# A change to a kernel

A Trainium2 kernel in Tile. Each change is traced through the code before it is run; then its result is given, and at the end why.

## The inputs

From the reference program:

~~~python
kernel_name = 'mk_adj_resnorm_d4_adj_64_10cda7'
~~~

The reference program's inputs, by name, type and shape:

~~~text
x: float32 [4096, 64]
adj: float32 [4096, 4096]
L0_gnn_weight: float32 [4, 64, 64]
L1_gnn_W_gat: float32 [64, 64]
L1_gnn_a_gat: float32 [128, 1]
L1_gnn_w_ih_e: float32 [192, 128]
L1_gnn_w_hh_e: float32 [192, 64]
L1_gnn_b_ih_e: float32 [192]
L1_gnn_b_hh_e: float32 [192]
L1_gnn_w_ih_n: float32 [192, 64]
L1_gnn_w_hh_n: float32 [192, 64]
L1_gnn_b_ih_n: float32 [192]
L1_gnn_b_hh_n: float32 [192]
L2_gnn_weight: float32 [64, 64]
L2_gnn_bias: float32 [64]
L3_gnn_weight: float32 [64, 64]
L3_gnn_bias: float32 [64]
~~~

## The kernel

This version passes the check below. Parts that the changes do not touch are left out, as marked.

~~~python
import math
from contextlib import ExitStack
import concourse.bass as bass
import concourse.tile as tile
from concourse import mybir
from concourse.masks import make_identity
from concourse._compat import with_exitstack
F32 = mybir.dt.float32
F32R = mybir.dt.float32r
BF16 = mybir.dt.bfloat16
U16 = mybir.dt.uint16
MASK = mybir.dt.float8e4
# ... lines 13 to 15 left out
PSUM = bass.MemoryType.PSUM
# ... lines 17 to 41 left out
def gnn4_kernel(
# ... lines 43 to 46 left out
    w_cheb: bass.AP,
    w_gat: bass.AP,
    a_gat: bass.AP,
# ... lines 50 to 57 left out
    w_dec: bass.AP,
    b_dec: bass.AP,
    w_hyp: bass.AP,
    b_hyp: bass.AP,
    out: bass.AP,
):
    nc = tc.nc
    P = 128
    N, F = x.shape
    NB = N // P
    GB = 4
    GW = GB * P
    NG = NB // GB
    CB = 4
    NCH = NB // CB
    H3 = 3 * F
    const = ctx.enter_context(tc.tile_pool(name="const", bufs=1))
    keep = ctx.enter_context(tc.tile_pool(name="keep", bufs=1))
    sm = ctx.enter_context(tc.tile_pool(name="sm", bufs=2))
    dram = ctx.enter_context(tc.tile_pool(name="dram", bufs=1, space=DRAM))
    def gcols(g):
        return slice(g * GW, (g + 1) * GW)
    staying = ctx.enter_context(ExitStack())
    staying_p = staying.enter_context(tc.tile_pool(name="staying", bufs=2, side="right"))
    front = ctx.enter_context(ExitStack())
    front_p = front.enter_context(tc.tile_pool(name="front", bufs=1, side="right"))
    going = ctx.enter_context(ExitStack())
    going_p = going.enter_context(tc.tile_pool(name="going", bufs=2))
    five = (going_p, going_p, staying_p, staying_p, front_p)
    places = []
    def row_tile(name):
        places.append(name)
        return five[(len(places) - 1) % 5].tile([P, GB, CB * P], F32, name=name, tag="raw")
    def load_raw(g, c):
        raw = row_tile("raw")
# ... lines 93 to 101 stand in the diff
    nc.vector.tensor_copy(identb, ident)
    not_ident = const.tile([P, P], F32, name="not_ident")
    nc.vector.tensor_scalar(not_ident, ident, -1.0, 1.0, ALU.mult, ALU.add)
    neg_inf = const.tile([P, 1], F32, name="neg_inf")
    nc.vector.memset(neg_inf, NEG_INF)
    one_col = const.tile([P, 1], F32, name="one_col")
    nc.vector.memset(one_col, 1.0)
    pair = const.tile([P, F], F32, name="pair")
    nc.vector.tensor_tensor(pair, ident[:, 0:F], ident[:, F:P], ALU.add)
    HP = P // 2
    QG = 4
    follow = const.tile([P, HP], BF16, name="follow")
    with tc.tile_pool(name="tri", bufs=1) as tri_p:
        tri = tri_p.tile([P, P], F32, name="tri")
        nc.vector.memset(tri, 1.0)
        nc.gpsimd.affine_select(
            out=tri, in_=tri, pattern=[[-1, P]], compare_op=ALU.is_gt, fill=0.0, base=0, channel_multiplier=1
        )
        lower, upper = slice(0, HP), slice(HP, P)
        nc.vector.scalar_tensor_tensor(
            follow[lower, :], ident[lower, lower], -float(MAX_NEIGH), tri[lower, lower], ALU.mult, ALU.add
        )
        nc.vector.tensor_scalar(tri[upper, :], tri[upper, :], -1.0, 1.0, ALU.mult, ALU.add)
        nc.vector.scalar_tensor_tensor(
            follow[upper, :], ident[upper, upper], float(MAX_NEIGH), tri[upper, upper], ALU.mult, ALU.add
        )
    nat_a = keep.tile([P, NB, F], F32, name="nat_a")
    tr_a = keep.tile([P, N], F32, name="tr_a")
    tr_x = tr_a[:, 0 : N // 2].rearrange("p (m n) -> p m n", n=P)
    def parts_tile(name):
        return keep.tile([P, NB, 2 * F], F32, name=name, tag="parts")
    before = parts_tile("before").rearrange("p b f -> p (b f)").rearrange("p (q k i) -> p q k i", q=2, k=CB)
    now = {}
    diag = keep.tile([P, NB], F32, name="diag")
    deg = keep.tile([P, NB], F32, name="deg")
    n2 = keep.tile([P, NB], F32, name="n2")
    no_negative = keep.tile([1, 1], mybir.dt.int32, name="no_negative")
# ... lines 139 to 169 stand in the diff
        nc.gpsimd.memset(t[:, :, F - 1], 1.0)
        nc.scalar.copy(t[:, :, 0 : F - 1], nat_a[:, gblocks(g), 0 : F - 1])
    def turn_pairs(pool, g):
        t = ones_in[g]
        ps = pool.tile([P, GB // 2, P], F32, name="post", tag="post")
        for m in range(GB // 2):
            in_order(nc.tensor.transpose(ps[:, m, :], t[:, 2 * m : 2 * m + 2, :].rearrange("p b f -> p (b f)"), ident))
        nc.scalar.copy(tr_x[:, g * GB // 2 : (g + 1) * GB // 2, :], ps)
    def split(g, src, w, sp_hi, sp_mid, sp_lo):
        gs, src = gblocks(g), src[:, :, 0:w]
        rest = sm.tile([P, GB, F], F32, name="sp_rest", tag="t0")[:, :, 0:w]
        nc.vector.tensor_copy(sp_hi[:, gs, 0:w], src)
        nc.vector.tensor_tensor(rest, src, sp_hi[:, gs, 0:w], ALU.subtract)
        nc.vector.tensor_copy(sp_mid[:, gs, 0:w], rest)
        nc.vector.tensor_tensor(rest, rest, sp_mid[:, gs, 0:w], ALU.subtract)
        nc.vector.tensor_copy(sp_lo[:, gs, 0:w], rest)
    def split_two(src, two):
        w = src.shape[2]
        high, rest = two[:, :, 0:w], two[:, :, F : F + w]
        nc.vector.tensor_copy(high.bitcast(F32R), src)
        nc.vector.tensor_tensor(rest.bitcast(F32R), src, high, ALU.subtract)
    def over_rows(t, n=F):
        return t.unsqueeze(2).to_broadcast([P, GB, n])
    def layernorm(dst, y, by_ln=False, by_scale=False):
# ... lines 194 to 212 left out
        if by_scale:
            nc.vector.scalar_tensor_tensor(s, mv[:, :, 0], -1.0, r, ALU.mult, ALU.mult)
            for b in range(GB):
                nc.scalar.activation(dst[:, b, :], y[:, b, :], AF.Identity, bias=s[:, b : b + 1], scale=r[:, b : b + 1])
            return
        nc.vector.tensor_tensor(dst, y, over_rows(mv[:, :, 0]), ALU.subtract)
        nc.vector.tensor_tensor(dst, dst, over_rows(r), ALU.mult)
    def layernorm_steps(dst, y, by_ln):
# ... lines 221 to 235 left out
        def normed():
            r = sm.tile([P, GB], F32, name="ln_r")
            nc.vector.reciprocal(r, s)
            nc.vector.tensor_tensor(r, ve, r, ALU.mult)
            nc.vector.tensor_tensor(s, s, r, ALU.add)
            nc.vector.reciprocal(r, s)
            nc.vector.tensor_scalar_mul(r, r, 2.0)
            nc.vector.tensor_tensor(dst, y, over_rows(mv[:, :, 0]), ALU.subtract)
            nc.vector.tensor_tensor(dst, dst, over_rows(r), ALU.mult)
        return spread_of, root, normed
    def centre(g):
        gs = gblocks(g)
        mean = sm.tile([P, GB], F32, name="mean")
        nc.vector.tensor_reduce(mean, nat_a[:, gs, 0:F], AX.X, ALU.add)
        nc.vector.tensor_scalar_mul(mean, mean, -1.0 / F)
        nc.vector.tensor_tensor(nat_a[:, gs, 0:F], nat_a[:, gs, 0:F], over_rows(mean), ALU.add)
    wg = const.tile([F, F], F32, name="wg")
    wd = const.tile([P, F], F32, name="wd")
    wh = const.tile([F, F], F32, name="wh")
# ... lines 255 to 271 stand in the diff
    whh_e = const.tile([P, GC + 4], F32, name="whh_e")
    whh_n = const.tile([P, GC], F32, name="whh_n")
    wq_signed = const.tile([P, 2, H3], F32, name="wq_signed")
    def attention_weights(wp, wps):
        HQ = H3 // 2
        raws = {
            name: wp.tile([HQ, 2, F], F32, name=f"raw_{name}") for name in ("ihp", "ihm", "ihn", "hhe", "hhn")
        }
        rows = {name: wp.tile([F + 1, H3], F32, name=f"row_{name}") for name in ("hhe", "hhn")}
        states = {name: wp.tile([P, GC + 4], F32, name=f"state_{name}") for name in ("hhe", "hhn")}
        twice = wp.tile([P, P], F32, name="twice")
        acol = wp.tile([F, 2], F32, name="acol")
        wih_n = wp.tile([F, H3], F32, name="wih_n")
# ... lines 285 to 299 stand in the diff
            lambda: [load_raw_weights("ihn", w_ih_n, 0), load_raw_weights("hhe", w_hh_e, 0)],
            lambda: [load_raw_weights("hhn", w_hh_n, 0), load_rest()],
            lambda: load_biases("hhe", b_ih_e, b_hh_e),
            lambda: load_biases("hhn", b_ih_n, b_hh_n),
        ]
        def turned(name):
            ps = wps.tile([F, H3], F32, name=f"turned_{name}", tag="post")
            for t in range(2):
                in_order(nc.tensor.transpose(ps[:, t * HQ : (t + 1) * HQ], raws[name][:, t, :], ident[0:HQ, 0:HQ]))
            return ps
        def leave_out(w):
            in_order(nc.vector.tensor_scalar(w[:, 0 : F - 1], w[:, 0 : F - 1], w[:, F - 1 : F], None, ALU.subtract))
            in_order(nc.vector.memset(w[:, F - 1 : F], 0.0))
        def first_input(name, dst):
            ps = turned(name)
            for q in range(2):
                nc.scalar.copy(dst[q * F : (q + 1) * F, 0:H3], ps)
        def second_input():
            nc.scalar.copy(wih_n, turned("ihn"))
        def both_halves():
            nc.gpsimd.memset(twice, 0.0)
            for q in range(2):
                nc.vector.tensor_copy(twice[0:F, q * F : (q + 1) * F], ident[0:F, 0:F])
                nc.vector.memset(twice[F : F + 1, (q + 1) * F - 1 : (q + 1) * F], 1.0)
        def leave(name):
            for t in range(2):
                leave_out(raws[name][:, t, :])
        def state_turned(name):
            ps, dst = turned(name), states[name]
            in_order(nc.scalar.copy(dst[0:F, F:H3], ps[:, 0 : 2 * F]))
            in_order(nc.scalar.copy(dst[0:F, 0:F], ps[:, 2 * F : H3]))
        def state(name, to):
            dst = states[name]
            row = rows[name][F : F + 1, :]
            in_order(nc.vector.tensor_tensor(dst[F : F + 1, F:H3], dst[F : F + 1, F:H3], row[:, 0 : 2 * F], ALU.add))
            in_order(nc.vector.tensor_copy(dst[F : F + 1, 0:F], row[:, 2 * F : H3]))
            in_order(nc.vector.tensor_scalar_mul(dst[:, 0:F], dst[:, 0:F], 0.5))
        def state_twice(name, to):
            w, dst = to.shape[1], states[name]
            ps = wps.tile([P, w], F32, name=f"state_ps_{name}", tag="post")
            in_order(nc.tensor.matmul(ps, lhsT=twice, rhs=dst[:, 0:w], start=True, stop=True))
            in_order(nc.scalar.copy(to, ps))
        def turned_gat():
            ps = wps.tile([F, F], F32, name="wgt_ps", tag="post")
            in_order(nc.tensor.transpose(ps, wg, ident[0:F, 0:F]))
            nc.scalar.copy(wgt, ps)
        def gat_and_cell():
            ps = wps.tile([F, H3], F32, name="wq_ps", tag="post")
            in_order(nc.tensor.matmul(ps, lhsT=wgt, rhs=wih_n, start=True, stop=True))
            for q in range(2):
                nc.scalar.copy(wq_signed[q * F : (q + 1) * F, q, :], ps)
            leave_out(wgt)
        def score_weights():
            ps = wps.tile([F, 2], F32, name="wa_ps", tag="post")
            in_order(nc.tensor.matmul(ps, lhsT=wgt, rhs=acol, start=True, stop=True))
# ... lines 355 to 359 left out
            for q in range(2):
                half = slice(q * F, (q + 1) * F)
                nc.vector.tensor_copy(wih_pp[half, H3 : H3 + 2], wa_two[:, 0, :])
                nc.vector.tensor_copy(wih_mm[half, H3 : H3 + 2], wa_two[:, 1, :])
            nc.vector.tensor_copy(wih_pp[0:F, H3 + 2 : H3 + 3], ident[0:F, F - 1 : F])
            nc.vector.tensor_copy(wih_mm[0:F, H3 + 3 : H3 + 4], ident[0:F, F - 1 : F])
        return loads, [
# ... lines 367 to 373 left out
        at = pool.tile([P, CB, GW], F32, name="at1", tag=tag)
        nc.sync.dma_start(at, adj_t[g][:, c * CB : (c + 1) * CB, :])
        return at
    def keep_mask(queue, mask, g, c):
        queue.dma_start(mask_t[g][:, c * CB : (c + 1) * CB, :].bitcast(F32), mask.bitcast(F32))
# ... lines 379 to 381 left out
    third_rows = sum(([NG - 1 - i, i] for i in range(NG // 2)), [])
    last_row = third_rows[-1]
    def normed_third(g, t_h, ps_p):
        gs = gblocks(g)
        o = ps_p.tile([P, GB, P], F32, name="post", tag="post")
        for b in range(GB):
            nc.tensor.transpose(o[:, b, :], t_h[:, cols(b)], ident)
        y = sm.tile([P, GB, F], F32, name="y0", tag="y")
        nc.vector.tensor_tensor(y, o[:, :, 0:F], nat_a[:, gs, :], ALU.add)
        nc.vector.tensor_tensor(y, o[:, :, F:P], y, ALU.add)
        layernorm(nat_a[:, gs, 0:F], y)
        centre(g)
        split_two(nat_a[:, gs, 0 : F - 1], now["parts"][:, gs, :])
    with tc.tile_pool(name="acc", bufs=1) as acc_p, tc.tile_pool(
        name="cols0", bufs=4
    ) as cols_p, tc.tile_pool(name="kept0", bufs=1) as kept_p, tc.tile_pool(name="diag0", bufs=2) as diag_p, tc.tile_pool(
        name="ps_t0", bufs=3, space=PSUM
    ) as ps_t, tc.tile_pool(name="ps_a0", bufs=1, space=PSUM) as ps_a, tc.tile_pool(
        name="ps_p0", bufs=2, space=PSUM
    ) as ps_p:
# ... lines 402 to 417 stand in the diff
            for t in t_w:
                nc.gpsimd.memset(t, 0.0)
        def halves(ps, k, rhs, jb, first, last):
            q = jb % 2
            in_order(nc.tensor.matmul(
                ps[q * F : (q + 1) * F, :], lhsT=cheb_n[:, jb, k, :], rhs=rhs,
                start=first, stop=last, skip_group_check=True,
            ))
        def both(ps, k, rhs, jb, first, last):
            in_order(nc.tensor.matmul(ps, lhsT=cheb_n[:, jb, k : k + 2, :], rhs=rhs, start=first, stop=last))
        def out_of(ps, name):
            t = acc_p.tile([P, GW], F32, name=name, tag=name if name == "t_h" else "tcol", bufs=2)
            nc.scalar.copy(t, ps)
            return t
        def new_post(w=F):
            return ps_p.tile([P, GB, w], F32, name="post", tag="post")
        def twice_into(to, t, g):
            if g > NG // 2:
                o = new_post(P)
                for b in range(GB):
                    in_order(nc.tensor.transpose(o[:, b, :], t[:, cols(b)], ident))
                ways = (o[:, :, 0:F], o[:, :, F:P])
            else:
                o = new_post()
                for b in range(GB):
                    in_order(nc.tensor.matmul(o[:, b, :], lhsT=t[:, cols(b)], rhs=pair, start=True, stop=True))
# ... lines 444 to 446 left out
        dpart = acc_p.tile([P, NG, NCH, GB], F32, name="dpart")
        lows = acc_p.tile([P, NG * NCH], F32, name="lows")
# ... lines 449 to 451 left out
        def after_first(g, t_h, w_ps, diag_at):
            gs = gblocks(g)
            d_ps = ps_a.tile([P, GW], F32, name="d_ps")
            t_d = acc_p.tile([P, GW], F32, name="t_d", tag="tcol", bufs=2)
            if g:
                in_order(nc.vector.tensor_tensor(t_h[0:F, :], w_ps[0:F, :], t_h[0:F, :], ALU.add))
                nc.scalar.copy(t_w[g % 2][F:P, :], w_ps[F:P, :])
            def first():
                twice_into(cheb_n[:, gs, 1, :], t_h, g)
            def on_diagonal():
                for k in range(CB):
                    halves(d_ps, 1, diag_at[:, k, :], g * GB + k, k < 2, k >= 2)
                if g:
                    in_order(nc.vector.tensor_tensor(t_d, d_ps, t_w[g % 2], ALU.add))
                else:
                    nc.scalar.copy(t_d, d_ps)
            def second():
                twice_into(cheb_n[:, gs, 2, :], t_d, g)
            def taken_off():
                nc.gpsimd.tensor_tensor(nat_a[:, gs, :], nat_a[:, gs, :], cheb_n[:, gs, 1, :], ALU.subtract)
            return [first, on_diagonal, second, taken_off]
# ... lines 473 to 480 stand in the diff
                aside[n].insert(1, lambda g=NG - 2 - n: turned_x(g))
# ... lines 482 to 487 stand in the diff
        for g in range(NG):
            h_ps = ps_a.tile([P, GW], F32, name="h_ps")
            w_ps = ps_a.tile([P, GW], F32, name="w_ps") if g else None
            row = {}
            for c in reversed(range(NCH)):
                raw = first_raw.pop() if first_raw else load_raw(g, c)
                if g == NG - 1 and 4 <= c < g:
                    at = kept_p.tile([P, CB, GW], F32, name="at", tag="at") if c == g - 1 else before[:, c - 4]
                else:
                    at = (diag_p if c == g else cols_p).tile([P, CB, GW], F32, name="at", tag="at")
                for k in range(CB):
                    jb = c * CB + k
                    tp = ps_t.tile([P, GW], F32, name="tp", tag="tp")
                    for b in range(GB):
                        in_order(nc.tensor.transpose(tp[:, cols(b)], raw[:, b, cols(k)], ident))
                        if g * GB + b == jb:
                            scrap = sm.tile([P, P], F32, name="scrap")
                            in_order(nc.vector.scalar_tensor_tensor(
                                scrap, raw[:, b, cols(k)], 1.0, ident, ALU.mult, ALU.mult,
                                accum_out=diag[:, jb : jb + 1],
                            ))
                    nc.scalar.copy(at[:, k, :], tp)
# ... lines 510 to 513 left out
                def tile_before(h_ps=h_ps, w_ps=w_ps, c=c, at=at, g=g, row=row):
                    for k in range(CB):
# ... lines 516 to 518 left out
                        else:
                            halves(h_ps, 0, at[:, k, :], jb, c == NCH - 1 and k < 2, c == g and k >= CB - 2)
# ... lines 521 to 525 left out
                if aside:
                    for work in aside.pop(0):
# ... lines 528 to 530 left out
                n = g * NCH + c
                in_order(nc.vector.tensor_reduce(lows[:, n : n + 1], raw.rearrange("p b j -> p (b j)"), AX.X, ALU.min))
                if g == NG - 1 or (g == NG - 2 and c == g):
# ... lines 534 to 543 left out
        low_ps = ps_p.tile([1, 1], F32, name="low_ps", tag="post")
# ... lines 545 to 549 left out
            at = free.tile([P, CB, GW], F32, name="at", tag="at" if free in (cols_p, kept_p) else "raw") if free else row_tile("at")
            nc.sync.dma_start(at, adj_t[g][:, c * CB : (c + 1) * CB, :])
            return at
        def after_second(g, ps):
            gs = gblocks(g)
            t_v = out_of(ps, "t_v")
            o = new_post(P)
            for b in range(GB):
                nc.tensor.transpose(o[:, b, :], t_v[:, cols(b)], ident)
            to = cheb_n[:, gs, 2, :]
            nc.vector.scalar_tensor_tensor(to, o[:, :, 0:F], 2.0, to, ALU.mult, ALU.add)
            nc.vector.tensor_tensor(nat_a[:, gs, :], o[:, :, F:P], nat_a[:, gs, :], ALU.add)
        held = {}
        def third_sums(g, ps):
            if g == last_row:
                nc.scalar.copy(sum_last, ps)
# ... lines 566 to 576 left out
        for g in reversed(range(NG - 1)):
            ps = ps_a.tile([P, GW], F32, name="pass2", tag=("h_ps", "w_ps")[g % 2])
            for c in reversed(range(g + 1, NCH)):
                at = load0(g, c)
                for k in range(CB):
                    both(ps, 1, at[:, k, :], c * CB + k, c == NCH - 1 and k == 0, c == g + 1 and k == CB - 1)
# ... lines 583 to 588 left out
        for g in range(NG):
            nc.vector.tensor_reduce(
                deg[:, gblocks(g)], dpart[:, g, :, :].rearrange("p c b -> p b c"), AX.X, ALU.add
# ... lines 592 to 594 left out
        for m, g in enumerate(third_rows):
            ps = ps_a.tile([P, GW], F32, name="pass3", tag=("h_ps", "w_ps")[m % 2])
            row = list(reversed(range(g + 1)))
# ... lines 598 to 616 left out
        with_at = [load1(pool, NG - 1, c, "raw") for c, pool in enumerate((staying_p, staying_p, front_p))]
# ... lines 618 to 622 left out
    tr_c = tr_x
    nat_b = tr_a[:, N // 2 : N].rearrange("p (b f) -> p b f", b=NB)
    middle = ctx.enter_context(ExitStack())
    late = middle.enter_context(tc.tile_pool(name="late", bufs=1))
    sup_two, over_two = [late.tile([P, NB, 2 * F], BF16, name=name) for name in ("sup_two", "over_two")]
    sup_lo, over_lo = [late.tile([P, NB, F], BF16, name=name) for name in ("sup_lo", "over_lo")]
    turns_of = [list(range(NG - QG, NG)), list(range(NG - QG))]
    def load2(to, groups, c):
        bs = slice(c * CB, (c + 1) * CB)
        further = slice(c * CB + 1, (c + 1) * CB + 1)
        for q, g in enumerate(groups):
            nc.sync.dma_start(to[q][0:HP, :, :], mask_t[g][HP:P, bs, :])
            nc.sync.dma_start(to[q][HP:P, :, :], mask_t[g][0:HP, further, :])
        for q, g in enumerate(groups):
            nc.sync.dma_start(to[QG + q], mask_t[g][:, bs, :])
# ... lines 638 to 645 left out
        for at in with_at[:2] for n in range(QG)
# ... lines 647 to 649 left out
    def group_end(g, Q, nb, tl, sums, a_t, wq, by_ln=False):
# ... lines 651 to 659 left out
        xg = nat_a[:, gblocks(g), 0:F]
        got = {}
        def blocks(h):
            return [slice(b, b + nb) for b in range(2 * h, 2 * h + 2, nb)]
        def new(ps_p):
            return ps_p.tile([P, nb, GW], F32, name="post", tag="post")
        def gates(ps_p, h, whh, w, pairs):
            for bs in blocks(h):
                got[bs.start] = ps = new(ps_p)
                for i in range(nb):
                    b = bs.start + i
                    half = slice(b % 2 * F, b % 2 * F + F)
                    in_order(nc.tensor.matmul(
                        ps[:, i, 0:w], lhsT=tr_x[half, (g * GB + b) // 2, :], rhs=whh[half, :],
                        start=True, stop=(not pairs)
                    ))
                for i in range(nb):
                    b = bs.start + i
                    for m, (t, wt) in enumerate(pairs):
                        in_order(nc.tensor.matmul(
                            ps[:, i, F:w], lhsT=t[:, cols(b)], rhs=wt, start=False, stop=(m == len(pairs) - 1)
                        ))
        def edge_gates(ps_p, h):
            gates(ps_p, h, whh_e, GC + 4, sums)
        def edge_tanh(ps_p, h):
            for bs in blocks(h):
                nc.scalar.activation(rz[:, bs, :], got[bs.start][:, :, F:H3], AF.Tanh, scale=0.5)
        def edge_rest(ps_p, h):
            for bs in blocks(h):
                ps = got.pop(bs.start)
                nc.vector.tensor_copy(e[:, bs, :], ps[:, :, GC : GC + 4])
                nc.vector.scalar_tensor_tensor(n[:, bs, :], rz[:, bs, 0:F], 1.0, ps[:, :, 0:F], ALU.add, ALU.mult)
                nc.vector.tensor_tensor(n[:, bs, :], n[:, bs, :], ps[:, :, H3:GC], ALU.add)
        def node_gates(ps_p, h):
            gates(ps_p, h, whh_n, GC, ())
        def node_sum(ps_p, h):
            for bs in blocks(h):
                nc.vector.tensor_tensor(gin[:, bs, :], gin[:, bs, :], got[bs.start][:, :, F:GC], ALU.add)
        def node_tanh(ps_p, h):
            hs = slice(2 * h, 2 * h + 2)
            nc.scalar.activation(rz[:, hs, :], gin[:, hs, 0 : 2 * F], AF.Tanh, scale=0.5)
        def node_rest(ps_p, h):
            for bs in blocks(h):
                ps = got.pop(bs.start)
                nc.vector.scalar_tensor_tensor(n[:, bs, :], rz[:, bs, 0:F], 1.0, ps[:, :, 0:F], ALU.add, ALU.mult)
            hs = slice(2 * h, 2 * h + 2)
# ... lines 706 to 708 left out
        def new_state(dst):
            nc.vector.tensor_tensor(dst, xg, n, ALU.subtract)
            nc.vector.scalar_tensor_tensor(dst, rz[:, :, F : 2 * F], 1.0, dst, ALU.add, ALU.mult)
            nc.vector.scalar_tensor_tensor(dst, dst, 0.5, n, ALU.mult, ALU.add)
        def scores(ps_p):
# ... lines 714 to 718 left out
            nc.vector.tensor_scalar(has, has, 1.0, -NEG_INF, ALU.subtract, ALU.mult)
# ... lines 720 to 726 left out
            for q in range(Q):
                nc.vector.tensor_tensor(s[:, :, q], s[:, :, q], top, ALU.subtract)
# ... lines 729 to 748 left out
        def gathered(ps_p, h):
            for bs in blocks(h):
                got[bs.start] = ps = new(ps_p)
                for i in range(nb):
                    in_order(nc.tensor.matmul(
                        ps[:, i, 0 : Q * H3], lhsT=a_t[:, cols(bs.start + i)], rhs=wq[:, 0:Q, :], start=True, stop=True
                    ))
        def shared(ps_p, h):
            for bs in blocks(h):
                ps = got.pop(bs.start)
                for i in range(nb):
                    b = bs.start + i
# ... lines 761 to 767 left out
        def summed(ps_p):
            got["y"] = y = sm.tile([P, GB, F], F32, name="y1", tag="y")
            nc.vector.tensor_tensor(edge, edge, node, ALU.add)
            for b in range(GB):
                jb = g * GB + b
                nc.vector.scalar_tensor_tensor(
                    y[:, b, :], edge[:, b, :], diag[:, jb : jb + 1], nat_a[:, jb, 0:F], ALU.mult, ALU.add
                )
        def normed(part):
            def step(ps_p):
                if part == 0:
                    got["norm"] = layernorm_steps(nat_b[:, gblocks(g), :], got["y"], by_ln)
# ... lines 780 to 782 left out
        def decay_parts(ps_p):
            split(g, nat_b[:, gblocks(g), :], F, sup_two[:, :, 0:F], sup_two[:, :, F : 2 * F], sup_lo)
            nc.vector.tensor_tensor(
                nat_b[:, gblocks(g), :], nat_b[:, gblocks(g), :], bd.unsqueeze(1).to_broadcast([P, GB, F]), ALU.add
            )
        def decay_copies(ps_p):
            for there, here in ((over_two, sup_two), (over_lo, sup_lo)):
                for q in range(2):
                    nc.gpsimd.dma_start(
                        there[(1 - q) * HP : (2 - q) * HP, gblocks(g), :], here[q * HP : (q + 1) * HP, gblocks(g), :]
# ... lines 793 to 816 left out
    def attention(signed, cols_p, sg, tl, ps_a, ps_p):
# ... lines 818 to 820 left out
        there = {n: at for n, at in enumerate(with_at)}
        def load(n):
# ... lines 823 to 838 left out
        def masks(n):
            g, c = order[n]
            load(n)
            at = there[n]
            if c == g:
                whole_mask(n)
                for k in range(CB):
                    in_order(nc.vector.tensor_tensor(at[:, k, cols(k)], at[:, k, cols(k)], not_ident, ALU.mult))
# ... lines 847 to 862 left out
        def wide(ps, two, c):
            for k in range(CB):
                jb = c * CB + k
                for q in range(Q):
                    in_order(nc.tensor.matmul(
                        ps[q], lhsT=parts[:, jb, :].bitcast(F32R), rhs=two[q][:, k, :].bitcast(F32R),
                        start=(jb == 0), stop=(jb == NB - 1),
                    ))
        def weighed(ps, of, c):
            for k in range(CB):
                for q in range(2) if signed else (k % 2,):
                    in_order(nc.tensor.matmul(
                        ps[q * F : (q + 1) * F, :], lhsT=nat_a[:, c * CB + k, 0:F],
                        rhs=of[q if signed else 0][:, k, :],
                        start=(c == 0 and k < 3 - Q), stop=(c == NCH - 1 and k >= CB - 3 + Q), skip_group_check=True,
# ... lines 878 to 884 left out
        order = [(g, c) for g in reversed(range(NG)) for c in range(NCH)]
        lead = 0 if signed else 2
        if not signed:
            for n in range(5):
                load(n)
        ahead = [masks(n) for n in range(lead)]
        steps = [nothing, nothing, lambda ps_p: put_ones(last_row), lambda ps_p: turn_pairs(ps_p, last_row)]
        for n, (g, c) in enumerate(order):
            if n == 0:
                normed_third(last_row, sum_last, ps_p)
            if not signed:
                load(n + 4)
                if n + 5 < len(order) - 3:
                    load(n + 5)
# ... lines 899 to 903 left out
            two, of = ahead.pop(0)
            work = [
                lambda: wide(wide_ps, two, c),
                lambda: weighed(a_ps, of, c),
            ]
            if c % 2 and c < NCH - 1:
# ... lines 910 to 916 left out
            if (g, c) == (0, 4):
                load2(first_masks, turns_of[0], NCH - 1)
            if c == NCH - 1:
                w_t = [tl.tile([P, GW], F32, name=f"p_t{q}") for q in range(Q)] if g else last_p
                a_t = tl.tile([P, GW], F32, name="a_t") if g else last_a
                nc.scalar.copy(w_t[0], wide_ps[0])
                if signed:
                    nc.vector.tensor_copy(w_t[1], wide_ps[1])
                nc.scalar.copy(a_t, a_ps)
# ... lines 926 to 930 left out
    for signed in (False, True):
        with cmp.Else() if signed else tc.If(all_positive > 0) as block:
            cmp = block
            with tc.tile_pool(name="cols1", bufs=3 if not signed else 2) as cols_p, tc.tile_pool(name="sign1", bufs=1) as sg, tc.tile_pool(
                name="tail1", bufs=1
            ) as tl, tc.tile_pool(name="ps_a1", bufs=1 if signed else 2, space=PSUM) as ps_a, tc.tile_pool(
# ... lines 937 to 941 left out
    nat_c = some[:, N // 2 : N].rearrange("p (b f) -> p b f", b=NB)
    tr_o = some[:, 0 : N // 4].bitcast(BF16).rearrange("p (m n) -> p m n", n=P)
    inside = const.tile([P, NB], F32, name="inside")
    rabs = const.tile([P, NB], F32, name="rabs")
    left = {}
    def prepare(two):
        bs = slice(two[0] * GB, (two[1] + 1) * GB)
        c, r = inside[:, bs], rabs[:, bs]
        nc.vector.tensor_scalar(c, n2[:, bs], -1.0, 1.0, ALU.mult, ALU.add)
# ... lines 951 to 953 left out
        nc.vector.tensor_tensor(
            nat_c[:, bs, 0 : F - 1], nat_a[:, bs, 0 : F - 1], r.unsqueeze(2).to_broadcast([P, 2 * GB, F - 1]), ALU.mult
        )
        nc.vector.scalar_tensor_tensor(nat_c[:, bs, F - 1], n2[:, bs], 1.0, r, ALU.add, ALU.mult)
        for g in two:
            left[g] = sides = sm.tile([P, GB, F], F32, name="sides", tag="o_sb")
            nc.gpsimd.memset(sides, 0.0)
            nc.vector.tensor_scalar(sides[:, :, 0], inside[:, gblocks(g)], 0.0, None, ALU.is_ge)
            nc.vector.tensor_scalar(sides[:, :, 1], inside[:, gblocks(g)], 0.0, None, ALU.is_lt)
    def turn_prepared(ps_p, g):
        ps = ps_p.tile([P, 2 * GB // 2, P], F32, name="post", tag="post")
        ms = slice(g * GB // 2, (g + 1) * GB // 2)
        for n, t in enumerate((nat_c[:, gblocks(g), :], left.pop(g))):
            for m in range(GB // 2):
                two = t[:, 2 * m : 2 * m + 2, :].rearrange("p b f -> p (b f)")
                nc.tensor.transpose(ps[:, n * GB // 2 + m, :], two, ident)
        nc.vector.tensor_copy(tr_c[:, ms, :], ps[:, 0 : GB // 2, :])
        nc.scalar.copy(tr_o[:, ms, :], ps[:, GB // 2 : GB, :])
    def constants3():
        to_right = const.tile([P, 2, P], F32, name="to_right", tag="whh_n")
        to_other = const.tile([P, 2, P], BF16, name="to_other", tag="wih_mm")
        spread = const.tile([P, F + 1], F32, name="spread", tag="whh_e")
        wh_x = const.tile([P, 2, F], F32, name="wh_x", tag="wih_pp")
        w = sm.tile([P, F], F32, name="w_right", tag="scrap")
        not_last = sm.tile([P, 1], F32, name="not_last", tag="low")
        nc.vector.tensor_scalar(not_last, pair[:, F - 1 : F], -1.0, 1.0, ALU.mult, ALU.add)
        nc.vector.tensor_scalar(w[:, 0 : F - 1], pair[:, 0 : F - 1], 1.0, -4.0 * SCALE, ALU.add, ALU.mult)
        nc.vector.tensor_scalar(w[:, 0 : F - 1], w[:, 0 : F - 1], not_last, None, ALU.mult)
        nc.vector.tensor_scalar_mul(w[:, F - 1 : F], pair[:, F - 1 : F], SCALE)
# ... lines 983 to 985 left out
        for q in range(2):
            half = slice(q * F, (q + 1) * F)
            two = slice(q * F, q * F + 2)
            for c in range(2):
                nc.vector.tensor_copy(to_right[half, q, c * F : (c + 1) * F], w[half, :])
                for n in range(2):
                    k = q * F + 1 - n
                    nc.vector.tensor_scalar_mul(
                        to_other[two, q, c * F + n : c * F + n + 1], ident[two, k : k + 1], OPPOSITE
                    )
        nc.vector.tensor_copy(spread[:, 0 : F - 1], pair[:, 0 : F - 1])
        nc.vector.tensor_scalar(spread[:, F - 1 : F], pair[:, F - 1 : F], -1.0, None, ALU.add)
        nc.vector.tensor_copy(spread[:, F : F + 1], pair[:, F - 1 : F])
        return to_right, to_other, spread, wh_x
    decayed = {}
    def ends(two):
        bs = slice(two[0] * GB, (two[1] + 1) * GB)
        x2 = nat_a[:, bs, 0:F]
# ... lines 1004 to 1008 left out
        def over_all(t):
            return t.unsqueeze(2).to_broadcast([P, 2 * GB, F])
        def summed(ps_p):
            o = ps_p.tile([P, GB, 2 * F], F32, name="post", tag="post")
            for b in range(GB):
                for q, g in enumerate(two):
                    nc.tensor.matmul(
                        o[:, b, q * F : (q + 1) * F], lhsT=decayed[g][:, cols(b)], rhs=wd, start=True, stop=True
                    )
            halves = "p (q b) f -> p q b f"
            nc.vector.tensor_tensor(
                x2.rearrange(halves, q=2), o.rearrange("p b (q f) -> p q b f", q=2),
                nat_b[:, bs, :].rearrange(halves, q=2), ALU.add,
# ... lines 1022 to 1030 left out
        def rest(ps_p):
# ... lines 1032 to 1036 left out
            nc.vector.tensor_tensor(x2, x2, over_all(mv[:, :, 0]), ALU.subtract)
            nc.vector.tensor_tensor(x2, x2, over_all(r), ALU.mult)
            nc.vector.scalar_tensor_tensor(s, mv[:, :, 1], float(F), r, ALU.mult, ALU.mult)
            nc.vector.tensor_tensor(n2[:, bs], s, r, ALU.mult)
            nc.vector.tensor_reduce(ve, x2, AX.X, ALU.add)
            nc.vector.tensor_scalar_mul(ve, ve, 1.0 / F)
            nc.vector.tensor_tensor(x2, x2, over_all(ve), ALU.subtract)
        return [summed, roots, rest, lambda ps_p: prepare(two)] + [
            lambda ps_p, g=g: turn_prepared(ps_p, g) for g in two
        ]
    with tc.tile_pool(name="mask2", bufs=3) as mk_p, tc.tile_pool(name="wt2", bufs=3) as wt_p, tc.tile_pool(
        name="ps_c2", bufs=1, space=PSUM
    ) as ps_c, tc.tile_pool(name="ps_a2", bufs=1, space=PSUM) as ps_a, tc.tile_pool(
        name="ps_p2", bufs=2, space=PSUM
    ) as ps_p:
        def masks2():
            return [mk_p.tile([P, CB, GW], MASK, name=f"m{n}") for n in range(2 * QG)]
        def gather_two(jb, half, a, wt, acc):
            for r in range(2):
                rows = slice(r * HP, (r + 1) * HP)
                in_order(nc.tensor.matmul(
                    acc[2 * a + r], lhsT=(sup_two if r == half else over_two)[rows, jb, :],
                    rhs=wt[half][a][rows, :].bitcast(BF16),
                    start=(jb == NB - 1 and half == 1), stop=(jb == 0 and half == 0), skip_group_check=True,
                ))
        def gather_lo(jb, half, wt, acc):
            for q in range(QG):
                a, r = divmod(q, 2)
                rows = slice(r * HP, (r + 1) * HP)
                to = (a + r) % 2 * F
                in_order(nc.tensor.matmul(
                    acc[q][to : to + F, :], lhsT=(sup_lo if r == half else over_lo)[rows, jb, :],
                    rhs=wt[half][a][rows, :].bitcast(BF16), start=False, stop=False, skip_group_check=True,
# ... lines 1070 to 1073 left out
        for turn, groups in enumerate(turns_of):
# ... lines 1075 to 1078 left out
            if turn == 0:
                chunks = {NCH - 1: (first_masks[QG:], first_masks[:QG])}
                chunks[NCH - 2] = load2(masks2(), groups, NCH - 2)
            else:
                chunks = {NCH - 1: load2(masks2(), groups, NCH - 1)}
            for h in reversed(range(2 * NB)):
                jb, odd = divmod(h, 2)
                c, k = divmod(jb, CB)
                if odd:
                    wt = [[wt_p.tile([P, GW], U16, name=f"wt{half}{a}") for a in range(2)] for half in range(2)]
                    if k == CB - 2 and c > 0 and c - 1 not in chunks:
                        chunks[c - 1] = load2(masks2(), groups, c - 1)
                for a in range(2):
                    for r in range(2):
                        in_order(nc.tensor.matmul(
                            cnt[a][r * HP : (r + 1) * HP, :], lhsT=follow, rhs=chunks[c][odd][2 * a + r][:, k, :],
                            start=(h == 2 * NB - 1), stop=True, skip_group_check=True,
# ... lines 1096 to 1100 left out
                for work in [gathers.pop(0) for _ in range(min(len(gathers), 4 if odd else 2))]:
# ... lines 1102 to 1104 left out
                two = [
                    lambda half=half, a=a, jb=jb, wt=wt, acc=acc: gather_two(jb, half, a, wt, acc)
                    for half in (1, 0) for a in range(2)
                ]
                lo = [lambda half=half, jb=jb, wt=wt, acc=acc: gather_lo(jb, half, wt, acc) for half in (1, 0)]
                gathers += lo + two if jb == 0 else two + lo
                if jb == 0:
                    def copies(ps_p, acc=acc, groups=groups):
                        for q, g in enumerate(groups):
                            decayed[g] = three.tile([P, GW], F32, name=f"sums{q}")
# ... lines 1115 to 1127 left out
    with tc.tile_pool(name="o3", bufs=1) as op, tc.tile_pool(name="cols3", bufs=3) as cols_p, tc.tile_pool(
        name="w3", bufs=4
    ) as wp3, tc.tile_pool(name="el3", bufs=3) as el, tc.tile_pool(name="f3", bufs=2) as fp, tc.tile_pool(
        name="r3", bufs=2
    ) as rp, tc.tile_pool(name="ps_v3", bufs=2, space=PSUM) as ps_v, tc.tile_pool(
        name="ps_a3", bufs=2, space=PSUM
    ) as ps_a, tc.tile_pool(name="ps_p3", bufs=2, space=PSUM) as ps_p:
# ... lines 1135 to 1137 left out
        kappa = op.tile([P, 2, NB], F32, name="kappa")
        rvs = [op.tile([P, GW], F32, name=f"rv{q}") for q in range(2)]
        ros = [op.tile([P, GW], BF16, name=f"ro{q}") for q in range(2)]
        def right(i):
            q = seq.index(i) % 2
            for to, w, t in ((rvs[q], to_right, tr_c), (ros[q], to_other, tr_o)):
                ps = ps_p.tile([P, GW], F32, name="post", tag="post")
                for b in range(GB):
                    nc.tensor.matmul(
                        ps[:, cols(b)], lhsT=w[:, b % 2, :], rhs=t[:, (i * GB + b) // 2, :], start=True, stop=True
                    )
                nc.scalar.copy(to, ps)
            return rvs[q], ros[q]
        seq = turns_of[0] + turns_of[1]
        tiles = [(i, j) for n, i in enumerate(seq) for j in seq[n:]]
        NT = len(tiles)
        own, mirrored = {}, {}
        nc.gpsimd.memset(tb[F:P, gcols(seq[0])], 0.0)
        for g in seq[1:]:
            nc.vector.memset(tb[0:F, gcols(g)], 0.0)
# ... lines 1158 to 1167 left out
        def columns(n):
            i, j = tiles[n // 2]
            return slice(2 * P if i == j and n % 2 else 0, GW)
        rights, sums, fs = {}, {}, {}
        vs, ws, rts = {}, {}, {}
        NU = 2 * NT
        def product(n):
# ... lines 1175 to 1179 left out
            for k in range(HB):
                jb = j * CB + (n % 2) * HB + k
                half = slice(jb % 2 * F, jb % 2 * F + F)
                in_order(nc.tensor.matmul(
                    vs[n][:, k, cs], lhsT=tr_c[half, jb // 2, :], rhs=rights[i][0][half, cs], start=True, stop=True
# ... lines 1185 to 1191 left out
        def opposite(n):
# ... lines 1193 to 1196 left out
            for k in range(HB):
                jb = j * CB + (n % 2) * HB + k
                half = slice(jb % 2 * F, jb % 2 * F + F)
                in_order(nc.tensor.matmul(
                    vs[n][:, k, cs], lhsT=tr_o[half, jb // 2, :], rhs=rights[i][1][half, cs],
# ... lines 1202 to 1207 left out
        def turn(n):
# ... lines 1209 to 1211 left out
            if i == j:
                tp = ps_p.tile([P, GW], F32, name="post", tag="post")
                for k in range(HB):
                    for b in range(HB):
                        nc.tensor.transpose(tp[:, cols(HB * k + b)], fs[t][:, b, cols(HB + k)], ident)
# ... lines 1217 to 1219 left out
            for b in (HB * h, HB * h + 1):
                tp = ps_p.tile([P, GW], F32, name="post", tag="post")
                for k in range(CB):
                    nc.tensor.transpose(tp[:, cols(k)], fs[t][:, k, cols(b)], ident)
# ... lines 1224 to 1226 left out
        def gather(t, h, tm):
            if t is not None:
                i, j = tiles[t]
                if i == j and h == 0:
                    sums[i] = ps_a.tile([P, GW], F32, name="sums_ps")
                bank = sums[i]
            else:
                bank = sums[seq[-1]]
            for k in (HB * h, HB * h + 1):
# ... lines 1236 to 1240 left out
                if tm is not None:
                    above, below = tiles[tm]
                    if k == 0 and above != seq[0]:
                        in_order(nc.tensor.matmul(
                            bank[F:P, :], lhsT=ident[:, F:P], rhs=tb[:, gcols(below)],
# ... lines 1246 to 1252 left out
            if tm is not None and h:
                to = tb[F:P, gcols(tiles[tm][1])]
                work.append(lambda: nc.scalar.copy(to, bank[F:P, :]))
            if t is not None and h and tiles[t][1] == seq[-1]:
                g = tiles[t][0]
                work.append(lambda: nc.scalar.copy(tb[0:F, gcols(g)], bank[0:F, :]))
                seam.extend(finals(g))
            return work
        def factors(ps_p):
            t = sm.tile([P, NB], F32, name="plus")
# ... lines 1263 to 1270 left out
        def weights(ps_p):
            ps = ps_p.tile([P, GW], F32, name="post", tag="post")
# ... lines 1273 to 1275 left out
            ps = ps_p.tile([P, GW], F32, name="post", tag="post")
            nc.tensor.matmul(ps[:, 0:F], lhsT=t, rhs=wh, start=True, stop=True)
            nc.vector.tensor_copy(spread_w, ps[:, 0:F])
            for q in range(2):
                half = slice(q * F, (q + 1) * F)
# ... lines 1281 to 1288 left out
                ps = ps_p.tile([P, GB, F + 1], F32, name="post", tag="post")
# ... lines 1290 to 1297 left out
                o = ps_p.tile([P, GB, 2, F], F32, name="post", tag="post")
# ... lines 1299 to 1345 left out
        while n < NU + 2 or turns or gathers:
# ... lines 1347 to 1361 left out
            if n >= 2 and n - 2 < NU:
# ... lines 1363 to 1372 left out
                before = t - 1 if t and tiles[t - 1][0] != tiles[t - 1][1] else None
# ... lines 1374 to 1400 left out
        before, last = seam[:-6], seam[-5:]
# ... lines 1402 to 1445 left out
~~~

## The check

Each version is built for the chip and then run in the instruction-level simulator with its race detector on. The run must end, and the outputs must be finite and agree with the reference within bounds. A version can fail by a data race, a semaphore race, a deadlock, NaN or inf, wrong values, a read of memory that it has not written, or a refusal by the build. The simulator fills memory that was never written with NaN and refuses most reads of bytes that still belong to an earlier tile. Tile gives a tile its slot at its first write; tiles of one tag take their slots in the order in which the code first writes them, while other ready work may be reordered; a deadlock over slots is found when the kernel is built.

## Change 1, to the kernel above

~~~diff
--- before.py
+++ after.py
@@ -93,9 +93,6 @@
         nc.sync.dma_start(raw, adj[gcols(g), c * CB * P : (c + 1) * CB * P].rearrange("(b p) j -> p b j", p=P))
         return raw
     first_raw = [load_raw(0, NCH - 1)]
-    w_poly = const.tile([F, 4, F], F32, name="w_poly")
-    for k in reversed(range(4)):
-        nc.sync.dma_start(w_poly[:, 3 - k, :], w_cheb[k, :, :])
     ident = const.tile([P, P], F32, name="ident")
     make_identity(nc, ident)
     identb = const.tile([P, P], BF16, name="identb")
@@ -139,31 +136,28 @@
     adj_t = [dram.tile([P, NB, GW], F32, name=f"adj_t{g}") for g in range(NG)]
     mask_t = [dram.tile([P, NB + 1, GW], MASK, name=f"mask_t{g}") for g in range(NG)]
     none_t = const.tile([HP, GW], MASK, name="none_t")
-    for g in reversed(range(NG)):
-        nc.scalar.dma_start(
+    cheb, w_poly = [before[:, q, 0, 0 : 4 * F].rearrange("p (k f) -> p k f", k=4) for q in range(2)]
+    def load_x(queue, g):
+        return queue.dma_start(
             nat_a[:, g * GB : (g + 1) * GB, :], x[g * GW : (g + 1) * GW, :].rearrange("(b p) f -> p b f", p=P)
         )
+    for g in reversed(range(NG // 2, NG)):
+        load_x(nc.scalar, g)
+    for q in range(2):
+        nc.gpsimd.dma_start(cheb[q * F : (q + 1) * F, :, :], w_cheb.rearrange("k i o -> i k o"))
+    for g in reversed(range(NG // 2)):
+        load_x(nc.gpsimd, g)
     def constant_fills():
         nc.gpsimd.memset(none_t, 0.0)
     def masks_behind():
         for g in range(NG):
-            nc.gpsimd.dma_start(mask_t[g][0:HP, NB, :], none_t)
+            in_order(nc.gpsimd.dma_start(mask_t[g][0:HP, NB, :], none_t))
     def in_order(ins):
         return tc.keep_in_program_order(ins)
     def cols(b):
         return slice(b * P, (b + 1) * P)
     def gblocks(g):
         return slice(g * GB, (g + 1) * GB)
-    def to_columns(pool, dst, src, w, copy):
-        ps = pool.tile([P, GW], F32, name="post", tag="post")
-        for b in range(GB):
-            in_order(nc.tensor.transpose(ps[0:w, cols(b)], src[:, b, :], ident))
-        copy(dst, ps[0:w, :])
-    def to_rows(pool, src, w):
-        ps = pool.tile([P, GB, w], F32, name="post", tag="post")
-        for b in range(GB):
-            nc.tensor.transpose(ps[:, b, :], src[:, cols(b)], ident[0:w, 0:w])
-        return ps
     ones_in = {}
     def put_ones(g):
         ones_in[g] = t = sm.tile([P, GB, F], F32, name="with_ones")
@@ -255,17 +249,19 @@
     bd = const.tile([P, F], F32, name="bd")
     bh = const.tile([P, F], F32, name="bh")
     def poly_weights():
-        in_order(nc.vector.tensor_tensor(w_poly[:, 2, :], w_poly[:, 2, :], w_poly[:, 0, :], ALU.subtract))
-        in_order(nc.vector.tensor_tensor(w_poly[:, 3, :], w_poly[:, 3, :], ident[0:F, 0:F], ALU.add))
+        in_order(nc.vector.tensor_copy(w_poly[:, 0, :], cheb[:, 3, :]))
+        in_order(nc.vector.tensor_copy(w_poly[:, 1, :], cheb[:, 2, :]))
+        in_order(nc.vector.tensor_tensor(w_poly[:, 2, :], cheb[:, 1, :], cheb[:, 3, :], ALU.subtract))
+        in_order(nc.vector.tensor_tensor(w_poly[:, 3, :], cheb[:, 0, :], pair, ALU.add))
     def load_decay():
         for q in range(2):
-            nc.sync.dma_start(wd[q * F : (q + 1) * F, :], w_dec)
-        nc.sync.dma_start(bd, b_dec.partition_broadcast(P))
+            in_order(nc.gpsimd.dma_start(wd[q * F : (q + 1) * F, :], w_dec))
+        in_order(nc.gpsimd.dma_start(bd, b_dec.partition_broadcast(P)))
     def decay_weights():
         in_order(nc.vector.tensor_scalar_mul(wd, wd, 2.0**DECAY_SHIFT))
     def load_hyp():
-        nc.sync.dma_start(wh, w_hyp)
-        nc.sync.dma_start(bh, b_hyp.partition_broadcast(P))
+        in_order(nc.gpsimd.dma_start(wh, w_hyp))
+        in_order(nc.gpsimd.dma_start(bh, b_hyp.partition_broadcast(P)))
     GC = 4 * F
     wih_pp = const.tile([P, H3 + 4], F32, name="wih_pp")
     wih_mm = const.tile([P, H3 + 4], F32, name="wih_mm")
@@ -285,15 +281,15 @@
         wgt = wp.tile([F, F], F32, name="wgt")
         wa_two = wp.tile([F, 2, 2], F32, name="wa_two")
         def load_raw_weights(name, src, c0):
-            nc.sync.dma_start(raws[name], src[:, c0 : c0 + F].rearrange("(t p) f -> p t f", p=HQ))
+            in_order(nc.gpsimd.dma_start(raws[name], src[:, c0 : c0 + F].rearrange("(t p) f -> p t f", p=HQ)))
         def load_biases(name, b_ih, b_hh):
             dst = states[name]
             nc.gpsimd.memset(dst, 0.0)
-            nc.sync.dma_start(dst[F : F + 1, F:GC], b_ih.unsqueeze(0))
-            nc.sync.dma_start(rows[name][F : F + 1, :], b_hh.unsqueeze(0))
+            in_order(nc.gpsimd.dma_start(dst[F : F + 1, F:GC], b_ih.unsqueeze(0)))
+            in_order(nc.gpsimd.dma_start(rows[name][F : F + 1, :], b_hh.unsqueeze(0)))
         def load_rest():
-            nc.sync.dma_start(wg, w_gat)
-            nc.sync.dma_start(acol, a_gat.rearrange("(t k) o -> k (t o)", t=2))
+            in_order(nc.gpsimd.dma_start(wg, w_gat))
+            in_order(nc.gpsimd.dma_start(acol, a_gat.rearrange("(t k) o -> k (t o)", t=2)))
             nc.gpsimd.memset(wq_signed, 0.0)
         loads = [
             lambda: [load_raw_weights("ihp", w_ih_e, 0), load_raw_weights("ihm", w_ih_e, F)],
@@ -402,16 +398,22 @@
         cheb_n = acc_p.tile([P, NB, 3, F], F32, name="cheb_n")
         t_w = [acc_p.tile([P, GW], F32, name=f"t_w{q}") for q in range(2)]
         def turned_x(g):
-            to_columns(ps_p, tr_a[0:F, gcols(g)], nat_a[:, gblocks(g), :], F, nc.scalar.copy)
+            ps = ps_p.tile([P, GB // 2, P], F32, name="post", tag="post")
+            for m in range(GB // 2):
+                two = nat_a[:, g * GB + 2 * m : g * GB + 2 * m + 2, :].rearrange("p b f -> p (b f)")
+                in_order(nc.tensor.transpose(ps[:, m, :], two, ident))
+            in_order(nc.scalar.copy(tr_x[:, g * GB // 2 : (g + 1) * GB // 2, :], ps))
         def x_products(g):
-            for h in range(2):
-                o = ps_p.tile([P, GB // 2, 4 * F], F32, name="post", tag="post")
-                bs = slice(g * GB + 2 * h, g * GB + 2 * h + 2)
+            os = [ps_p.tile([P, GB // 2, 4 * F], F32, name="post", tag="post") for m in range(GB // 2)]
+            for n in range(2):
                 for b in range(2):
+                    m, half = (n + b) % 2, slice(b * F, (b + 1) * F)
                     in_order(nc.tensor.matmul(
-                        o[:, b, :], lhsT=tr_a[0:F, cols(g * GB + 2 * h + b)],
-                        rhs=w_poly.rearrange("p k f -> p (k f)"), start=True, stop=True
+                        os[m][:, b, :], lhsT=tr_x[half, g * GB // 2 + m, :],
+                        rhs=w_poly[half, :, :].rearrange("p k f -> p (k f)"), start=True, stop=True
                     ))
+            for m, o in enumerate(os):
+                bs = slice(g * GB + 2 * m, g * GB + 2 * m + 2)
                 in_order(nc.scalar.copy(cheb_n[:, bs, :, :].rearrange("p b k f -> p b (k f)"), o[:, :, 0 : 3 * F]))
                 in_order(nc.scalar.copy(nat_a[:, bs, :], o[:, :, 3 * F : 4 * F]))
         def zero_halves():
@@ -473,8 +475,7 @@
         win = ExitStack()
         win_p = win.enter_context(tc.tile_pool(name="win", bufs=1, side="right"))
         loads, weight_steps = attention_weights(win_p, ps_p)
-        aside = [[constant_fills], [load_decay, zero_halves], [load_hyp]]
-        aside += [[load] for load in loads] + [[masks_behind], [decay_weights]]
+        aside = [[constant_fills], [zero_halves], []] + [[load] for load in loads] + [[load_decay], [load_hyp]]
         for n in range(NG):
             aside[n].insert(0, lambda g=NG - 1 - n: x_products(g))
             if n + 1 < NG:
@@ -482,6 +483,7 @@
         while weight_steps:
             row, c = divmod(len(aside), NCH)
             aside.append([weight_steps.pop(0)] if c and NCH - 1 - c > row else [])
+        aside += [[] for _ in range(3 * NCH - len(aside))] + [[masks_behind], [decay_weights]]
         turned_x(NG - 1)
         poly_weights()
         tile_before = None
~~~

### Trace

1. The hunks, with F = 64 (`pair` adds `ident[:, 0:F]` and `ident[:, F:P]`), GW = 512, GB = CB = 4.
- H1: the `const` tile `w_poly` [F, 4, F] and its four sync loads are removed.
- H2: `cheb` and `w_poly` become views of `before`; half of the x loads and two `w_cheb` loads go to the gpsimd queue; `masks_behind` gets `in_order`; `to_columns` and `to_rows` are removed.
- H3: `poly_weights` builds `w_poly` from `cheb` on 128 partitions; decay and hyp loads move to gpsimd.
- H4: the attention weight loads move from sync to gpsimd with `in_order`.
- H5: `turned_x` transposes block pairs into `tr_x`; `x_products` takes two "post" tiles and alternates partition halves.
- H6: the order of the `aside` list changes.
- H7: `masks_behind` and `decay_weights` move to the end of `aside`.

2. Sizes. The lines `4 <= c < g` at g = NG-1, `before[:, c - 4]` with q = 2, and `kept_p` at c = g-1 fit NG = 8, NB = 32, N = 4096: c = 4, 5 use `before`, c = 6 uses `kept_p`. The parts tile is 32 × 128 = 4096 floats; split q = 2, k = 4 gives i = 512 = GW, which agrees with the `at` shape [P, CB, GW].

3. The views. `before[:, q, 0, 0 : 4 * F]` is 256 floats: `cheb` is columns 0..255, `w_poly` columns 2048..2303. They are disjoint and inside the tile. The two DMAs fill partitions 0..63 and 64..127 of `cheb`, all 4 × 64 columns, with `"k i o -> i k o"`, so `cheb[p, k, :] = w_cheb[k, p % 64, :]`. Both sides are fp32, with 256-byte contiguous runs and partitions in dim 0; 64 × 4 descriptors each is a small count. Nothing unwritten is left for `poly_weights` to read.

4. `poly_weights` values. Old: slot 3-k held W_k, so the slots were W3, W2, W1, W0; then slot 2 became W1 - W3 and slot 3 W0 + I. New: slot 0 = `cheb[:, 3]`, slot 1 = `cheb[:, 2]`, slot 2 = `cheb[:, 1] - cheb[:, 3]`, slot 3 = `cheb[:, 0] + pair`. `pair[p, f]` is 1 where f = p mod 64, the identity on each half. Both halves equal the old table. All operands start at partition 0, so the split-quadrant hang of the Vector engine is not in play.

5. Is `w_poly` overwritten while needed? `before[:, c - 4]` is written by `nc.scalar.copy(at[:, k, :], tp)` only at g = 7, c = 5 and 4, trips 58 and 59. The last `x_products(0)` sits in `aside[7]`, the eighth trip. Same tile, so Tile tracks the write after the read. The tile's slot is now taken at the start; it is the first tile of tag "parts" in the printed code, `keep` has bufs = 1, and the later `now["parts"]` tile follows it as before. The line that makes that tile is left out.

6. x loads. `reversed(range(4, 8))` on scalar and `reversed(range(4))` on gpsimd cover g = 0..7. `load_x` calls nothing defined later. Plain fp32 copies are legal from either queue.

7. Removed helpers. The only printed caller of `to_columns` was the old `turned_x`; no printed line calls `to_rows`. Left-out lines cannot be checked.

8. `turned_x(7)`. m = 0 takes blocks 28, 29 as [128, 128]; `nat_a` is [P, NB, F], so `(b f)` is contiguous. The output `ps[:, 0, :]` holds block 28 on partitions 0..63 and block 29 on 64..127. The tile is 256 floats, inside one bank. The copy goes to `tr_x[:, 14:16, :]`; `tr_x` has 2048 / 128 = 16 entries, so 15 is the last. For g = 0 it is entries 0, 1.

9. `x_products(7)`, the four matmuls:
- n=0, b=0: m=0, rows 0..63, `os[0][:, 0]`, block 28
- n=0, b=1: m=1, rows 64..127, `os[1][:, 1]`, block 31
- n=1, b=0: m=1, rows 0..63, `os[1][:, 0]`, block 30
- n=1, b=1: m=0, rows 64..127, `os[0][:, 1]`, block 29

All four slices are written, and `bs = 28 + 2m .. +2` matches them. `lhsT` and `rhs` share `half`, so both start at the same partition. Each is a single matmul with `start=True`; clearing the bits of the bank leaves the other slice's data. Each tile is 2 × 256 × 4 = 2048 bytes, one bank.

10. Do two row tiles write one bank at once? K = 64 with start 0 or 64 makes two row tiles. The Trainium skill, "PSUM — Partial Sum Buffer", states that different row tiles cannot access one bank at the same time, that software must synchronise them, and that such a pair raises the collision error. Pair 1-2 uses different banks. Pair 2-3 does not: matmul 2 (rows 64..127) and matmul 3 (rows 0..63) are neighbours on TensorE and both write `os[1]`, all 128 output partitions, columns 256..511 and 0..255. Disjoint columns do not help, since the rule is by bank and quadrant.

11. What orders matmuls 2 and 3? `in_order` fixes program order only. The Trainium skill, "TensorE: Matmul & The Clock Gate", states that matmuls start and end in order but that those on different row groups run concurrently, a few ns apart. Matmul 3 shares its row tile with matmul 1 and waits behind it, but matmul 2 starts just after matmul 1, so matmul 3 can begin at about the time matmul 2 drains: no instruction holds it until matmul 2 ends. The old code used rows 0..63 only and had no such pair.

12. A correction to the weight of step 11. The passing `gates` writes `ps[:, i, 0:w]` from alternating halves, but its tile is [P, nb, GW], one bank per i; `product` writes `vs[n][:, k, cs]`, likewise a 512-column bank per k. The existing code thus keeps each row tile in its own bank, and the new `x_products` is the one printed place that does not. Against this, the two writes touch different bytes, and the language rule that two TensorE instructions get queue order only gives no semaphore. Matmuls 1 and 4 on `os[0]` are held apart: 4 follows 3's start, which follows 1 on the same rows. Pair 2-3 has no such chain.

13. Slots. `ps_p` has bufs = 2. Order: `turned_x(7)`, then per trip `turned_x(g-1)` and `x_products(g)` in the list order. `os[0]` and `os[1]` take both slots; each waits for earlier tiles whose copies depend on nothing later. No cycle appears.

14. `aside`. Three entries, five loads and two more give 10, so `aside[0..7]` exist. Weight steps start at index 10 (row 1, c = 2), after loads at 3..7. `load_decay` at 8 precedes `decay_weights` at index 25 or later; `none_t` is set at 0, before `masks_behind`; `zero_halves` at 1 precedes row 1. With 64 trips, both last entries are reached. In `load_biases` the memset and DMA share a tile and are tracked.

15. Later `tr_x`. `turn_pairs` rewrites the same entries in the same layout afterwards.

16. Weighing. Values, coverage, slots and list order all close. The open point is matmuls 2 and 3 of `x_products`, adjacent, on different row tiles, in the one bank `os[1]`, with only program order between them, met on the first trip. The byte ranges are disjoint, which leaves room for a pass, but the forecast is a PSUM bank conflict.

Verdict before the run: it fails with a data race (chance of passing: 45 in 100).

### Result

The version failed with a data race.

~~~text
PsumBankConflict: PSUM bank conflict (core 0): PE WRITE(post_225) and the earlier PE WRITE(post_225) both use PSUM bank 6, partitions 0-31, and nothing orders them: the earlier instruction is PE instruction #20 and engine PE is only synchronized with PE instructions through #6. PSUM collision: two Tensor Engine matmuls from different row tiles (stationary operands at SBUF partitions 64 and 0, tiling mode 64x128) write the same PSUM bank quadrant (partitions 0-127 and 0-127) without ordering. The PE array runs different row tiles of one tiling mode concurrently; on trn2 this is NRT error 1004 (PSUM_COLLISION) at 4 or more fp32 columns per matmul and silently wrong sums at 1-2 columns.
Prior Instruction I-227 :  PE Matmult out=[dt.float32@post_225_set+256:[[512, 128], [1, 256]]] in=[dt.float32@before_105_set+264192:[[4096, 64], [1, 256]], dt.float32@tr_a_104_set+264064:[[4096, 64], [1, 128]]] start_tensor_calc=True stop_tensor_calc=True tile_size=(64, 128) tile_position=(64, 0) 
Current Instruction I-228 :  PE Matmult out=[dt.float32@post_225_set:[[512, 128], [1, 256]]] in=[dt.float32@before_105_set+2048:[[4096, 64], [1, 256]], dt.float32@tr_a_104_set+1920:[[4096, 64], [1, 128]]] start_tensor_calc=True stop_tensor_calc=True tile_size=(64, 128) tile_position=(0, 0) 
~~~

## Trying a fix

Steps 10 and 11 found it: `I-227` (stationary rows at 64) and `I-228` (rows at 0) are matmuls 2 and 3, both writing `post_225`, bank 6. A repair must tie each bank to one row half; `gates`, `gather_two` and `gather_lo` already do.

~~~diff
--- before.py
+++ after.py
@@ -410,11 +410,13 @@
                     m, half = (n + b) % 2, slice(b * F, (b + 1) * F)
                     in_order(nc.tensor.matmul(
-                        os[m][:, b, :], lhsT=tr_x[half, g * GB // 2 + m, :],
+                        os[b][:, m, :], lhsT=tr_x[half, g * GB // 2 + m, :],
                         rhs=w_poly[half, :, :].rearrange("p k f -> p (k f)"), start=True, stop=True
                     ))
-            for m, o in enumerate(os):
-                bs = slice(g * GB + 2 * m, g * GB + 2 * m + 2)
-                in_order(nc.scalar.copy(cheb_n[:, bs, :, :].rearrange("p b k f -> p b (k f)"), o[:, :, 0 : 3 * F]))
-                in_order(nc.scalar.copy(nat_a[:, bs, :], o[:, :, 3 * F : 4 * F]))
+            gs = gblocks(g)
+            for q, o in enumerate(os):
+                to_n = cheb_n[:, gs, :, :].rearrange("p (m q) k f -> p q m (k f)", q=2)[:, q]
+                to_a = nat_a[:, gs, :].rearrange("p (m q) f -> p q m f", q=2)[:, q]
+                in_order(nc.scalar.copy(to_n, o[:, :, 0 : 3 * F]))
+                in_order(nc.scalar.copy(to_a, o[:, :, 3 * F : 4 * F]))
         def zero_halves():
             for t in t_w:
~~~

Now `os[0]` takes only rows 0 to 63 and `os[1]` only rows 64 to 127, one bank each, so neighbouring matmuls of different row tiles never share a bank. Slice m of `os[q]` is block 2m + q of the group, and the strided copies put it there. Bank and slot counts stay. The risks are the combined `rearrange` and a later fault in the moved loads; both look smaller than the chance of a pass. Chance of passing: 82 in 100.

The patched version passed the check.

The run confirms that one row half per bank cures the fault; no wait is added, the change's paired layout stays, and the patched version was not run on a chip. "A repair must" is too strong: a real wait between the matmuls would also do. That `gather_two` and `gather_lo` keep their banks apart rests on the left-out allocation of `acc`. The moved loads were not tested alone.

## Why change 1 failed

The deciding rule is stated both in the message and in the Trainium skill, "PSUM — Partial Sum Buffer": matmuls from different row tiles of one tiling mode must not write one bank and quadrant unsynchronised. With 256 fp32 columns each, a trn2 chip would likely raise error 1004, so the harm is not confined to the checker. Before the change, one row tile did all the products, so queue order was enough.

The trace in hindsight. Steps 9 to 11 decided it, naming matmuls 2 and 3 on `os[1]`. The doubt of steps 12 and 16 is settled: disjoint bytes do not save the pair. Two claims were guesses: step 11's "waits behind it" and step 12's "held apart" for matmuls 1 and 4. By the message's rule that pair on `os[0]` is likely unordered too (not run); the patched version no longer has it. Step 12's bank per `k` in `product`, and steps 5, 7 and 14, rested on left-out lines.

To carry over. When a change makes matmuls take their operands from different row tiles, as here from partitions 0 and 64, list for each PSUM bank and quadrant which row tiles write it. Writes to one bank and quadrant by matmuls of one tiling mode should come from one row tile, or have a real wait or an explicit drain between those of different row tiles; program order and disjoint columns do not suffice.
